# A change to a kernel

A Trainium2 kernel in raw Bass. Each change is traced through the code before it is run; then its result is given, and at the end why.

## The inputs

From the reference program:

~~~python
kernel_name = 'mk_gps_d1_gnn_r8_d618f6'
~~~

The reference program's inputs, by name, type and shape:

~~~text
x: float32 [6250, 256]
src: int32 [200000]
dst: int32 [200000]
edge_weight: float32 [200000]
L0_gnn_W_self: float32 [256, 256]
L0_gnn_W_neighbor: float32 [256, 256]
L0_gnn_bias: float32 [256]
L0_mix_w_qkv: float32 [1536, 256]
L0_mix_w_out: float32 [256, 512]
L0_mix_b_out: float32 [256]
L0_ffn_Wg: float32 [8, 256]
L0_ffn_bg: float32 [8]
L0_ffn_W1: float32 [8, 1024, 256]
L0_ffn_b1: float32 [8, 1024]
L0_ffn_W2: float32 [8, 256, 1024]
L0_ffn_b2: float32 [8, 256]
~~~

## The kernel

This version passes the check below. Parts that the changes do not touch are left out, as marked.

~~~python
import numpy as np
import concourse.bass as bass
from concourse import mybir
# ... lines 4 to 9 stand in the diff
P = 128
NODES = 6250
TILES = -(-NODES // P)
ROWS = TILES * P
D = 256
KD = D // P
EDGES = 200000
GT = 8
RING = 4
# ... lines 19 to 38 stand in the diff
INNER = HEADS * DH
PAIRS = INNER // P
E, H = 8, 1024
HJ = H // P
TOPK = 2
SLOT_TILES = 2 * -(-((ROWS * TOPK + E * (P - 1)) // P) // 2)
# ... lines 45 to 50 left out
INV = 7
# ... lines 52 to 62 left out
        self.tensor, self.at = tensor, 0
    def take(self, *shape, dtype=F32):
        n = int(np.prod(shape))
        view = self.tensor[:, self.at:self.at + n]
        self.at += n
        if dtype != F32:
            view = view.bitcast(dtype)
        if len(shape) == 2:
            view = view.rearrange("p (a b) -> p a b", a=shape[0])
        elif len(shape) == 3:
            view = view.rearrange("p (a b c) -> p a b c", a=shape[0], b=shape[1])
        return view
# ... lines 75 to 77 left out
def over_tiles(eng, body, ring=2):
# ... lines 79 to 84 left out
def over_tiles_lagged(eng, head, both, tail, ring=2):
# ... lines 86 to 99 left out
class Steps:
    def __init__(self, eng, s):
        self.eng, self.s, self.n = eng, s, 0
    def __call__(self, ins):
        ins.then_inc(self.s, 1)
        self.n += 1
        self.eng.wait_ge(self.s, self.n)
def graph_layer(nc, x, src, dst, dst_fwd, dst_rev, ew, w_self, w_nb, gnn_bias, w_q, w_kv, w_o, b_out, w_g, b_g, w_1, b_1, w_2, b_2, out):
    ctx = ExitStack()
    with ctx:
        def sb(name, shape, dt=F32):
            return ctx.enter_context(nc.sbuf_tensor(name, shape, dt))
        def ps(name, cols):
            return ctx.enter_context(nc.psum_tensor(name, [P, cols], F32))
        def sem(name):
            return ctx.enter_context(nc.semaphore(name))
        support_d = nc.dram_tensor("support_d", (ROWS, D), F32).ap()
        xnT_d = nc.dram_tensor("xnT_d", (TILES, P, D), F32).ap()
        xn2_d = nc.dram_tensor("xn2_d", (ROWS, D), F32).ap()
        rows = lambda t: t.rearrange("(t p) d -> p t d", p=P)
        ident = sb("ident", [P, P])
# ... lines 121 to 127 stand in the diff
        xn = sb("xn", [P, DEEP, D])
        xT = sb("xT", [P, 2, KD, P])
        sup = sb("sup", [P, 2, D])
        bias = sb("bias", [P, D])
        bias2 = sb("bias2", [P, D])
        st = sb("st", [P, TILES, 6])
        lnv = sb("lnv", [P, 6, TILES])
        mean, var, rstd, tmpa, tmpb, std = (lnv[:, i, :] for i in range(6))
        gtab = sb("gtab", [1, 2 * (GROUPS + 1)], I32)
# ... lines 137 to 143 stand in the diff
        gidx = sb("gidx", [P, 2], I32)
        sidx = sb("sidx", [P, 2], I32)
        rown = sb("rown", [P, 1])
        ttab = sb("ttab", [1, 1 + SLOT_TILES], I32)
        wg = sb("wg", [P, KD, E])
        bg = sb("bg", [P, E])
        b1T = sb("b1T", [P, E * HJ])
        big = sb("big", [P, 2 * E * HJ * D])
        accs = sb("accs", [P, TILES * D])
# ... lines 153 to 160 stand in the diff
        S = early.take(GT, P)
        wkv = early.take(KD, 2 * INNER)
# ... lines 163 to 183 stand in the diff
        gmax = early.take(GROUPS)
        gcol = early.take(4)
        grow = early.take(8, GROUPS)
        rrow = early.take(3, ROUNDS)
        assert early.at <= at_A
        early.at = at_A
        dfwd = early.take(CHUNKJ * P, dtype=I32)
        drev = early.take(CHUNKJ * P, dtype=I32)
        early.at = at_A
# ... lines 193 to 205 left out
        early.at = KEPT
# ... lines 207 to 211 left out
        dots = early.take(PAIRS, P)
        assert early.at == big.shape[1], early.at
        R = R_[:, :].rearrange("p (r n) -> p r n", n=RCOLS)
        L = xn[:, :, :].rearrange("p a d -> p (a d)")[:, 0:2 * UNROLL * P].rearrange("p (u q) -> p u q", q=P)
        apart = [v.rearrange("p (u q) -> p u q", q=P)[:, 0:UNROLL, :] for v in (
            sup[:, :, :].rearrange("p a d -> p (a d)"), xT[:, :, :, :].rearrange("p a k q -> p (a k q)"))]
        GH = GROUPS // 2
        psA = [ps(f"psA{i}", 512) for i in range(2)]
        psBB = ctx.enter_context(nc.psum_tensor("psBB", [P, 2, 512], F32))
        psB = [psBB[:, i, :] for i in range(2)]
        psC = [ps(f"psC{i}", 512) for i in range(2)]
        psD = ps("psD", 512)
        psE = ps("psE", 512)
        passed = sem("passed")
        def wait_apart(eng, *waits):
            for w, v in waits:
                wait(eng, w, v)
            if any(not isinstance(v, int) for _, v in waits):
# ... lines 230 to 247 stand in the diff
            return v.rearrange("p k n -> p (k n)")
# ... lines 249 to 259 left out
        x_in = [sem(f"x_in{c}") for c in range(7)]
        e_in, w_in, b_in, ed_in = sem("e_in"), sem("w_in"), sem("b_in"), sem("ed_in")
        k_done, k_more = sem("k_done"), sem("k_more")
        v1, v1b, v1c = sem("v1"), sem("v1b"), sem("v1c")
        stats1, std1 = sem("stats1"), sem("std1")
# ... lines 265 to 269 left out
        with nc.Block() as block:
            @block.sync
            def _(sp):
# ... lines 273 to 280 left out
                def store(c):
# ... lines 282 to 285 left out
                    sp.dma_start(support_d[bass.ds(c.t * P, P), :], sup[:, c.s, :]).then_inc(sup_out[c.s], 16)
# ... lines 287 to 291 left out
            def _(pool):
                nc.gpsimd.memset(ident[:, :], 0.0).then_inc(k_done, 1)
                nc.gpsimd.memset(before[:, :], 1.0).then_inc(k_done, 1)
                nc.gpsimd.memset(ones[:, :], 1.0).then_inc(k_done, 1)
                nc.gpsimd.memset(epsc[:, :], EPS).then_inc(k_done, 1)
                nc.gpsimd.iota(iota_i[:, :], pattern=[[1, P]], base=0, channel_multiplier=0).then_inc(k_done, 1)
                pool.wait_ge(k_done, 5)
                nc.gpsimd.affine_select(out=ident[:, :], in_=ident[:, :], compare_op=ALU.not_equal, fill=1.0,
                                        base=0, pattern=[[-1, P]], channel_multiplier=1).then_inc(k_done, 1)
# ... lines 301 to 331 stand in the diff
                    wait_apart(act,
# ... lines 333 to 335 left out
                    nc.scalar.activation(flat(xT[:, c.s, :, :]), psA[c.s][:, 0:D], ACT.Copy).then_inc(xT_ready, 1)
# ... lines 337 to 345 left out
                over_tiles_lagged(act, evacuate, both, take_support)
# ... lines 347 to 360 stand in the diff
                dve.wait_ge(rng_T, 1)
                r = psB[0][0:GH, :].rearrange("g (q p) -> g q p", q=4)
                step(nc.vector.tensor_reduce(gcol[0:GH, 0:2], r[:, 0:2, :], AX.X, ALU.min))
# ... lines 364 to 370 stand in the diff
                rmax, rscan, rall = (rrow[0:1, i, :] for i in range(3))
                step(nc.vector.tensor_reduce(rmax, hi.rearrange("p (r s) -> p r s", s=RING), AX.X, ALU.max))
                step(nc.vector.tensor_tensor_scan(rscan, rmax, rmax, -1.0, ALU.max, ALU.max))
                step(nc.vector.tensor_scalar(rmax, rscan, float(HEAVY), None, ALU.is_lt))
# ... lines 375 to 404 left out
                def norm(c):
                    dve.wait_ge(xn_read, c.t + 1)
                    nc.vector.tensor_scalar(xn[:, c.s, :], acc[:, c.t, :], mean[:, bass.ds(c.t, 1)],
                                            rstd[:, bass.ds(c.t, 1)], ALU.subtract, ALU.mult).then_inc(xn_ready, 1)
                    nc.vector.tensor_tensor(acc[:, c.t, :], acc[:, c.t, :], bias[:, :], ALU.add).then_inc(v1c, 1)
# ... lines 410 to 416 stand in the diff
                for q, v in enumerate((gmin, gmin, gmax, gmax)):
                    half = v[:, (q % 2) * GH:(q % 2 + 1) * GH]
                    last = nc.tensor.transpose(psB[0][0:GH, q * P:(q + 1) * P], half, ident[:, :])
# ... lines 420 to 443 left out
                over_tiles_lagged(pe, turn, both, support)
# ... lines 445 to 467 stand in the diff
                sp.dma_start(wkv, w_kv.rearrange("(k p) d -> p k d", p=P)).then_inc(kw_in, 16)
                def load_x(kt):
# ... lines 470 to 481 stand in the diff
            @block.gpsimd
            def _(pool):
                r0 = pool.value_load(r0tab[0:1, 0:1], min_val=0, max_val=ROUNDS - LIGHT_LEAST)
                HALF = RING * GT // 2
# ... lines 486 to 503 stand in the diff
                                   (group_used, i * RING + s + 1))
                        for t in range(GT):
                            nc.gpsimd.indirect_dma_start(
# ... lines 507 to 541 stand in the diff
                               (kv_mm, kt + 2),
                               (v2k, kt * 2 + 1))
                    for c in range(2):
                        nc.scalar.activation(sq[:, c * INNER:(c + 1) * INNER], psA[c][:, :], ACT.Square).then_inc(kv_sq, 1)
                def root(kt):
                    wait_apart(act, (v2k, kt * 2 + 2))
# ... lines 548 to 580 stand in the diff
                step(nc.vector.tensor_reduce(low(cmin), by_chunk(drev), AX.X, ALU.min))
# ... lines 582 to 596 stand in the diff
                    row = crow[0:1, i, 0:CHUNKP]
# ... lines 598 to 610 left out
                dve.sem_inc(counts, 1)
                dve.wait_ge(counts_row, 1)
                f, c, turns, scan, tmp = (wrow[0:1, i, :] for i in range(5))
# ... lines 614 to 642 left out
                dve.sem_inc(v2k, 1)
                dve.sem_inc(kv_w, 1)
                dve.wait_ge(dots_mm, 1)
                r0 = dve.value_load(r0tab[0:1, 0:1], min_val=0, max_val=ROUNDS - LIGHT_LEAST)
                block_before = dve.alloc_register("block_before")
                dve.reg_mov(block_before, 0)
                def add_sum(n1):
                    b = within(dve.snap(block_before), 0, TILES - 1)
# ... lines 651 to 691 stand in the diff
                               (dots_mm, kt + 1))
                    for c in range(2):
                        nc.vector.tensor_tensor(
                            per_head(kvn[:, c * INNER:(c + 1) * INNER]), per_head(psA[c][:, :]),
# ... lines 696 to 731 stand in the diff
                                            ident[0:CHUNKP, 0:CHUNKP], start=True, stop=True)
# ... lines 733 to 738 left out
                pe.wait_ge(counts, 1)
                for out_, v in ((psD, below), (psE, above)):
                    for j in range(CHUNKJ):
                        last = nc.tensor.matmul(out_[0:1, 0:WINDOWS], ones[0:CHUNKP, 0:1], v[0:CHUNKP, j, :],
# ... lines 743 to 778 stand in the diff
                               (kvn_ready, kt * 2 + 1))
                    for c in range(2):
                        for k in range(KD):
                            last = nc.tensor.matmul(psA[c][:, :], xk[:, k, :], wkv[:, k, c * INNER:(c + 1) * INNER],
# ... lines 783 to 825 stand in the diff
        xl_in = [sem(f"xl_in{s}") for s in range(2)]
        x1_mm, x1_add = sem("x1_mm"), sem("x1_add")
        stats3, std3, x1_out = sem("stats3"), sem("std3"), sem("x1_out")
        xn3_ready, xn3_read, xT3_ready, gate_mm = (sem(n) for n in ("xn3_ready", "xn3_read", "xT3_ready", "gate_mm"))
        gap, gap_exp, chosen, counted = (sem(n) for n in ("gap", "gap_exp", "chosen", "counted"))
        xn2_out = [sem(f"xn2_out{s}") for s in range(DEEP)]
        ew_in, b2_in, tok_ready, dummy_ready = sem("ew_in"), sem("b2_in"), sem("tok_ready"), sem("dummy_ready")
        places, inv_ready, inv_ph, inv_mm = (sem(n) for n in ("places", "inv_ready", "inv_ph", "inv_mm"))
        inv_L_ready = sem("inv_L_ready")
        route = Arena(accs)
        TE = (TILES, E)
        lg, eq, cand, one1, one2, lg2, both_, ta, tb, exc, slot = (route.take(*TE) for _ in range(11))
        m1, m2, i1, gapv, gexp, den = (route.take(TILES) for _ in range(6))
        te, tc, td, base = (route.take(E) for _ in range(4))
# ... lines 840 to 847 left out
        inv.at = max(inv.at, route.at)
        prob, tok1 = inv.take(TOPK, TILES), inv.take(TOPK, TILES)
        hi, lo = inv.take(TOPK, TILES), inv.take(TOPK, TILES)
# ... lines 851 to 855 left out
        with nc.Block() as block:
            @block.sync
            def _(sp):
# ... lines 859 to 884 left out
            def _(pool):
# ... lines 886 to 1276 left out
    def padded(v, n, value=0):
# ... lines 1278 to 1308 left out
~~~

## The check

Each version is built for the chip and then run in the instruction-level simulator with its race detector on. The run must end, and the outputs must be finite and agree with the reference within bounds. A version can fail by a data race, a semaphore race, a deadlock, NaN or inf, wrong values, a read of memory that it has not written, or a refusal by the build. The simulator fills memory that was never written with NaN and refuses most reads of bytes that still belong to an earlier tile. The race detector takes semaphore waits and drains, with what follows from them, as order. Queue order serves between TensorE's matmuls and transposes, except in the row-tile case below; on another engine it does not order a compute instruction's write after an earlier compute instruction's read, whatever the distance. It also counts as data races, when nothing orders them, two engines on one PSUM bank and 32-partition quadrant, reads included; two matmuls from different row tiles of one tiling mode into one bank and quadrant; and two Pool instructions in which different Q7 cores both read or both write the same 16 partitions, the cores being counted from each operand's start partition. A wait on an engine's compute instruction covers its earlier compute instructions. Most reads of SBUF or PSUM bytes last written under another tensor's name are refused, padding included.

## Change 1, to the kernel above

~~~diff
--- before.py
+++ after.py
@@ -4,6 +4,7 @@
 from contextlib import ExitStack
 F32 = mybir.dt.float32
 I32 = mybir.dt.int32
+I16 = mybir.dt.int16
 ALU = mybir.AluOpType
 ACT = mybir.ActivationFunctionType
 AX = mybir.AxisListType
@@ -19,20 +20,25 @@
 GROUPS = RING * -(-EDGES // (P * GT * RING))
 ECOLS = GROUPS * GT
 ROUNDS = GROUPS // RING
-HEAVY = 6
+HEAVY = 5
 WIDE = 4
 WINDOWS = HEAVY * P // WIDE
 PER_BLOCK = P // WIDE
-STEPS = 4
-PER_STEP = PER_BLOCK // STEPS
+PER_TURN = 4
+TURNS = PER_BLOCK // PER_TURN
+GROUPS_TURN = 3
+GROUPS_BLOCK = GROUPS_TURN * TURNS + 2
+KV_BLOCK = TURNS + 1
+KV_TAIL = TILES - HEAVY * KV_BLOCK
 RCOLS = TILES * WIDE
 UNROLL = 3
 CHUNKP = 98
 CHUNKJ = ECOLS // CHUNKP
 assert CHUNKP * CHUNKJ == ECOLS
-LIGHT_LEAST = HEAVY * (STEPS + 1) + 1
+LIGHT_LEAST = -(-(HEAVY * GROUPS_BLOCK + KV_TAIL + 1) // RING)
 STREAM = 7
-assert TILES % STREAM == 0 and TILES == HEAVY * 2 * STEPS + 1
+MASK = 2 ** 20 - 1
+assert TILES % STREAM == 0 and KV_TAIL > 0
 NKEY = TILES * P
 assert ROUNDS % 2 == 1
 HEADS, DH = 8, 64
@@ -121,7 +127,6 @@
         iota = sb("iota", [P, P])
         ones = sb("ones", [P, P])
         before = sb("before", [P, P])
-        blockno = sb("blockno", [P, TILES])
         iota8 = sb("iota8", [P, E])
         iota_i = sb("iota_i", [P, P], I32)
         epsc = sb("epsc", [P, 1])
@@ -137,7 +142,8 @@
         r0tab = sb("r0tab", [1, 1], I32)
         wtab = sb("wtab", [1, 2 * (WINDOWS + 2)], I32)
         zeros = sb("zeros", [P, 1])
-        R_ = sb("R_", [P, 2 * 2 * UNROLL * RCOLS])
+        R_ = sb("R_", [P, 2 * UNROLL * RCOLS])
+        sup_s_ = sb("sup_s_", [P, 3 * D])
         slot_tok = sb("slot_tok", [P, SLOT_TILES + AHEAD], I32)
         slot_out = sb("slot_out", [P, SLOT_TILES], I32)
         slot_p = sb("slot_p", [P, SLOT_TILES])
@@ -153,8 +159,7 @@
         acc = accs[:, :].rearrange("p (t d) -> p t d", d=D)
         early = Arena(big)
         srcs = early.take(ECOLS + 2 * GT, dtype=I32)
-        dloc = early.take(ECOLS)
-        dblk = early.take(ECOLS)
+        dstf = early.take(ECOLS)
         wts = early.take(ECOLS + UNROLL)
         key = early.take(ECOLS + UNROLL)
         nlo = early.take(ECOLS + UNROLL)
@@ -163,21 +168,19 @@
         sq = early.take(2 * INNER)
         kvn = early.take(2 * INNER)
         idxs = early.take(RING * GT, dtype=I32)
-        wm = early.take(GT)
         kvs = early.take(3, 2 * HEADS)
         xk = early.take(KD, P)
         wmean = early.take(KD, 2 * HEADS)
-        wshift = early.take(WINDOWS)
-        iw = early.take(2, RCOLS)
-        iw_base = early.take(RCOLS)
         wfirst = early.take(WINDOWS + 1)
-        sup_s = early.take(STREAM, D)
+        nodes = early.take(TILES * P // 2).bitcast(I16)
+        sup_more = early.take(STREAM - 3, D)
+        sup_s = [sup_s_[:, s * D:(s + 1) * D] for s in range(3)] + [sup_more[:, s, :] for s in range(STREAM - 3)]
         at_G = early.at
         G = early.take(RING, GT, D)
         at_A = early.at
         A = early.take(TILES, P)
         assert early.at <= big.shape[1] - PAIRS * P, early.at
-        dsti = key[:, 0:ECOLS].bitcast(I32)
+        dsti = nlo[:, 0:ECOLS].bitcast(I32)
         early.at = at_G
         wn = early.take(KD, D)
         gmin = early.take(GROUPS)
@@ -230,18 +233,24 @@
                 eng.sem_inc(passed, 1)
         def within(v, low, high):
             return nc.s_assert_within(v, low, high, skip_runtime_bounds_check_because="it follows from the tables")
-        def loaded(eng, words):
+        def loaded(eng, words, *bounds):
             _, values = nc.values_load_multi_w_load_instructions(
-                words, [eng.engine], min_val=0, max_val=2 ** 23)
+                words, [eng.engine], min_val=0, max_val=MASK,
+                skip_runtime_bounds_check_because="the tables hold counts")
             return values
-        def pairs_of(eng, g):
-            first, block0, end = loaded(eng, gtab[0:1, bass.ds(g * 2, 3)])
-            return within(first, 0, GROUPS * TILES), within(block0, 0, TILES - 1), within(end, 1, GROUPS * TILES)
+        def count(eng, v, low, high):
+            return within(eng.snap(v & MASK), low, high)
+        def groups_of(eng, g, n):
+            words = loaded(eng, gtab[0:1, bass.ds(g * 2, 2 * n + 1)])
+            first = [count(eng, v, 0, GROUPS * TILES) for v in words[0::2]]
+            blocks = [within(v, 0, TILES - 1) for v in words[1::2]]
+            return [(first[j], blocks[j], within(first[j + 1], 1, GROUPS * TILES)) for j in range(n)]
         def windows_of(eng, W):
-            pb0, f0, pb1, f1, end0, _, end1 = loaded(eng, wtab[0:1, bass.ds(W * 2, 7)])
+            words = loaded(eng, wtab[0:1, bass.ds(W * 2, 2 * PER_TURN + 3)])
             turns = WINDOWS * ECOLS
-            return [(s, within(a, 0, turns), within(f, 0, ECOLS), within(e, 1, turns))
-                    for s, (a, f, e) in enumerate(((pb0, f0, end0), (pb1, f1, end1)))]
+            begin = [count(eng, v, 0, turns) for v in words[0::2]]
+            return [(j, begin[j], within(words[2 * j + 1], 0, ECOLS), within(begin[j + 2], 1, turns))
+                    for j in range(PER_TURN)]
         def chunk(eng, kk, pb, f, t):
             return within(eng.snap((kk - pb) * UNROLL + f + t), 0, ECOLS + UNROLL - 1)
         def flat(v):
@@ -301,31 +310,27 @@
                 nc.gpsimd.affine_select(out=before[:, :], in_=before[:, :], compare_op=ALU.is_ge, fill=0.0,
                                         base=-1, pattern=[[1, P]], channel_multiplier=-1).then_inc(k_done, 1)
                 nc.gpsimd.tensor_copy(iota[:, :], iota_i[:, :]).then_inc(k_done, 1)
-                nc.gpsimd.tensor_copy(blockno[:, :], iota_i[:, 0:TILES]).then_inc(k_done, 1)
+                pool.wait_ge(k_done, 8)
+                nc.gpsimd.tensor_scalar(iota8[:, :], iota[:, 0:E], -float(E), None, ALU.add).then_inc(k_done, 1)
                 pool.wait_ge(k_done, 9)
-                nc.gpsimd.tensor_scalar(iota8[:, :], iota[:, 0:E], -float(E), None, ALU.add).then_inc(k_done, 1)
-                pool.wait_ge(k_done, 10)
                 nc.gpsimd.iota(wfirst.bitcast(I32), pattern=[[WIDE, WINDOWS + 1]], base=0, channel_multiplier=0).then_inc(k_more, 1)
-                nc.gpsimd.iota(wshift.bitcast(I32), pattern=[[NKEY, HEAVY], [WIDE, PER_BLOCK]], base=0,
-                               channel_multiplier=0).then_inc(k_more, 1)
-                nc.gpsimd.iota(iw_base.bitcast(I32), pattern=[[P, TILES], [1, WIDE]], base=0, channel_multiplier=0).then_inc(k_more, 1)
+                nc.gpsimd.iota(nodes, pattern=[[1, TILES * P]], base=0, channel_multiplier=0).then_inc(k_more, 1)
                 nc.gpsimd.memset(zeros[:, :], 0.0).then_inc(k_more, 1)
                 nc.gpsimd.memset(srcs[:, ECOLS:], 0).then_inc(k_more, 1)
                 nc.gpsimd.memset(wts[:, ECOLS:], 0.0).then_inc(k_more, 1)
                 nc.gpsimd.memset(nlo[:, ECOLS:], 0.0).then_inc(k_more, 1)
+                pool.wait_ge(k_more, 6)
+                nc.gpsimd.tensor_copy(wfirst, wfirst.bitcast(I32)).then_inc(k_more, 1)
                 pool.wait_ge(k_more, 7)
-                for v in (wfirst, wshift, iw_base):
-                    nc.gpsimd.tensor_copy(v, v.bitcast(I32)).then_inc(k_more, 1)
-                pool.wait_ge(k_more, 10)
                 nc.gpsimd.iota(grow[0:1, 7, :].bitcast(I32), pattern=[[1, GROUPS]], base=0, channel_multiplier=0).then_inc(k_more, 1)
-                pool.wait_ge(k_more, 11)
+                pool.wait_ge(k_more, 8)
                 nc.gpsimd.tensor_copy(grow[0:1, 7, :], grow[0:1, 7, :].bitcast(I32)).then_inc(k_more, 1)
             @block.scalar
             def _(act):
                 act.dma_start(bias[:, :], gnn_bias.partition_broadcast(P)).then_inc(b_in, 16)
                 act.dma_start(bias2[:, :], b_out.partition_broadcast(P)).then_inc(b_in, 16)
                 act.sem_inc(xT_ready, 2)
-                act.wait_ge(k_done, 10)
+                act.wait_ge(k_done, 9)
                 act.wait_ge(stats1, 1)
                 nc.scalar.activation(std, var, ACT.Sqrt, bias=epsc[:, :], scale=1.0).then_inc(std1, 1)
                 def evacuate(c):
@@ -347,14 +352,13 @@
             @block.vector
             def _(dve):
                 step = Steps(dve, v1)
-                dve.wait_ge(k_done, 10)
+                dve.wait_ge(k_done, 9)
                 dve.wait_ge(e_in, 16)
-                blk_i, loc_i = dblk.bitcast(I32), dloc.bitcast(I32)
+                blk_i = key[:, 0:ECOLS].bitcast(I32)
                 step(nc.vector.tensor_scalar(blk_i, dsti, 7, None, ALU.arith_shift_right))
-                step(nc.vector.tensor_scalar(loc_i, dsti, P - 1, None, ALU.bitwise_and))
-                step(nc.vector.tensor_copy(dblk, blk_i))
-                step(nc.vector.tensor_copy(dloc, loc_i))
-                by_group = dblk.rearrange("p (g t) -> p g t", t=GT)
+                step(nc.vector.tensor_copy(key[:, 0:ECOLS], blk_i))
+                step(nc.vector.tensor_copy(dstf, dsti))
+                by_group = key[:, 0:ECOLS].rearrange("p (g t) -> p g t", t=GT)
                 step(nc.vector.tensor_reduce(gmin, by_group, AX.X, ALU.min))
                 step(nc.vector.tensor_reduce(gmax, by_group, AX.X, ALU.max))
                 dve.sem_inc(rng_cols, 1)
@@ -364,7 +368,7 @@
                 step(nc.vector.tensor_reduce(gcol[0:GH, 2:4], r[:, 2:4, :], AX.X, ALU.max))
                 dve.sem_inc(rng_red, 1)
                 dve.wait_ge(rng_row, 1)
-                dve.wait_ge(k_more, 12)
+                dve.wait_ge(k_more, 9)
                 lo, hi, cnt, total, zero, big_ = (grow[0:1, i, :] for i in range(6))
                 step(nc.vector.tensor_copy(lo, psB[1][0:1, 0:GROUPS]))
                 step(nc.vector.tensor_copy(hi, psB[1][0:1, GROUPS:2 * GROUPS]))
@@ -410,7 +414,7 @@
                 over_tiles(dve, norm)
             @block.tensor
             def _(pe):
-                pe.wait_ge(k_done, 10)
+                pe.wait_ge(k_done, 9)
                 pe.sem_inc(xn_read, 2)
                 pe.sem_inc(sup_mm, 2)
                 pe.wait_ge(rng_cols, 1)
@@ -445,23 +449,24 @@
         kw_in, xk_in = sem("kw_in"), sem("xk_in")
         idx_ready = sem("idx_ready")
         gathered = [sem(f"gathered{s}") for s in range(RING)]
-        group_used = sem("group_used")
-        v2, v2k, wm_ready, s_ready, s_used, ps_free = (sem(n) for n in (
-            "v2", "v2k", "wm_ready", "s_ready", "s_used", "ps_free"))
+        landed, group_used = sem("landed"), sem("group_used")
+        v2, v2k, s_ready, s_used, ps_free = (sem(n) for n in (
+            "v2", "v2k", "s_ready", "s_used", "ps_free"))
         kv_w, kv_mm, kv_sq, kv_std, kvn_ready, dots_mm = (sem(n) for n in (
             "kv_w", "kv_mm", "kv_sq", "kv_std", "kvn_ready", "dots_mm"))
         reach, reach_row, reach_excl, reach_col, counts, counts_row, tables = (sem(n) for n in (
             "reach", "reach_row", "reach_excl", "reach_col", "counts", "counts_row", "tables"))
-        iw_ready, abs_ready, l_ready, r_ready, lr_used = ([sem(f"{n}{s}") for s in range(2)] for n in (
-            "iw_ready", "abs_ready", "l_ready", "r_ready", "lr_used"))
+        abs_ready, l_ready, r_ready, lr_used = ([sem(f"{n}{s}") for s in range(2)] for n in (
+            "abs_ready", "l_ready", "r_ready", "lr_used"))
         evicted, applied, apply_added = (sem(n) for n in ("evicted", "applied", "apply_added"))
-        gathered_w = [sem(f"gathered_w{s}") for s in range(2)]
+        summed = [sem(f"summed{s}") for s in range(2)]
         sup_in = [sem(f"sup_in{s}") for s in range(STREAM)]
         sup_used = sem("sup_used")
         part = [p[:, 0:RCOLS] for p in (psD, psE)]
         mark = [p[:, RCOLS:RCOLS + 1] for p in (psD, psE)]
         whole = psC[1][:, 0:D]
-        parts_of = [range(0, 13), range(13, 25), range(25, 37), range(37, TILES)]
+        used_mark = psD[:, 511:512]
+        halves = [range(0, 25), range(25, TILES)]
         with nc.Block() as block:
             @block.sync
             def _(sp):
@@ -470,12 +475,15 @@
                     sp.wait_ge(kv_mm, kt + 1)
                     sp.dma_start(flat(xk), xnT_d[bass.ds(kt, 1), :, :].rearrange("a p d -> (a p) d")).then_inc(xk_in, 16)
                 with sp.Fori(0, HEAVY) as b:
-                    with sp.Fori(0, 2 * STEPS) as j:
-                        load_x(b * (2 * STEPS) + j)
-                    for hi in range(TILES):
-                        sp.wait_ge(sup_used, b * TILES + hi + 1)
-                        sp.dma_start(sup_s[:, hi % STREAM, :], support_d[hi * P:(hi + 1) * P, :]).then_inc(sup_in[hi % STREAM], 16)
-                load_x(TILES - 1)
+                    with sp.Fori(0, KV_BLOCK) as j:
+                        load_x(b * KV_BLOCK + j)
+                    with sp.Fori(0, TILES // STREAM) as h:
+                        for s in range(STREAM):
+                            sp.wait_ge(sup_used, b * TILES + h * STREAM + s + 1)
+                            sp.dma_start(sup_s[s],
+                                         support_d[bass.ds(h * (STREAM * P) + s * P, P), :]).then_inc(sup_in[s], 16)
+                with sp.Fori(HEAVY * KV_BLOCK, TILES) as kt:
+                    load_x(kt)
                 sp.wait_ge(xk_in, 16 * TILES)
                 for s in range(STREAM):
                     sp.wait_ge(sup_in[s], 16 * HEAVY * (TILES // STREAM))
@@ -486,18 +494,14 @@
                 def take_sources(r, h):
                     nc.gpsimd.tensor_copy(idxs[:, h * HALF:(h + 1) * HALF],
                                           srcs[:, bass.ds(r * (RING * GT) + h * HALF, HALF)]).then_inc(idx_ready, 1)
+                def tell_landed(s, value):
+                    pool.wait_ge(gathered[s], value)
+                    pool.sem_inc(landed, 1)
                 def gather_round(i, later):
                     for s in range(RING):
                         if s == 1:
-                            if later:
-                                wait_apart(pool,
-                                           (gathered[2], i * (16 * GT)),
-                                           (gathered[3], i * (16 * GT)))
                             take_sources(within(pool.snap(r0 + i), 0, ROUNDS - 1), 1)
                         if s == 3:
-                            wait_apart(pool,
-                                       (gathered[0], i * (16 * GT) + 16 * GT),
-                                       (gathered[1], i * (16 * GT) + 16 * GT))
                             take_sources(within(pool.snap(r0 + i + 1), 0, ROUNDS), 0)
                         wait_apart(pool,
                                    (idx_ready, i * 2 + s // 2 + 1),
@@ -507,35 +511,39 @@
                                 out=G[:, s, t, :], out_offset=None, in_=support_d,
                                 in_offset=bass.IndirectOffsetOnAxis(ap=idxs[:, s * GT + t:s * GT + t + 1], axis=0),
                             ).then_inc(gathered[s], 16)
+                            if t == GT // 2 and s > 0:
+                                tell_landed(s - 1, i * (16 * GT) + 16 * GT)
+                            elif t == GT // 2 and later:
+                                tell_landed(RING - 1, i * (16 * GT))
                 take_sources(r0, 0)
                 gather_round(0, False)
-                with pool.Fori(1, within(pool.snap(ROUNDS - r0), LIGHT_LEAST, ROUNDS)) as i:
+                rounds = within(pool.snap(pool.snap(ROUNDS - r0) & MASK), LIGHT_LEAST, ROUNDS)
+                with pool.Fori(1, rounds) as i:
                     gather_round(i, True)
+                tell_landed(RING - 1, rounds * (16 * GT))
             @block.scalar
             def _(act):
                 act.wait_ge(tables, 1)
-                def select_source(W, s, pb, f, end):
-                    wait_apart(act, (r_ready[s], pb * UNROLL + 1))
-                    nc.scalar.activation(iw[:, s, :], iw_base, ACT.Identity, bias=wshift[:, bass.ds(W + s, 1)],
-                                         scale=1.0).then_inc(iw_ready[s], 1)
+                def select_source(j, pb, f, end):
+                    s = j % 2
                     with act.Fori(pb, end) as kk:
                         for t in range(UNROLL):
                             c = chunk(act, kk, pb, f, t)
-                            wait_apart(act, (l_ready[s], kk * UNROLL + t + 1))
+                            act.wait_ge(l_ready[s], kk * UNROLL + t + 1)
                             nc.scalar.activation(apart[s][:, t, :], iota[:, :], ACT.Abs, bias=nlo[:, bass.ds(c, 1)],
                                                  scale=1.0).then_inc(abs_ready[s], 1)
                         for t in range(UNROLL):
                             wait_apart(act,
                                        (abs_ready[s], kk * UNROLL + t + 1),
-                                       (lr_used[s], kk * UNROLL + t + 1 + UNROLL))
+                                       (lr_used[s], kk * UNROLL + t + 1))
                             nc.scalar.activation(L[:, s * UNROLL + t, :], apart[s][:, t, :], ACT.Relu, bias=ones[:, 0:1],
                                                  scale=-1.0).then_inc(l_ready[s], 1)
-                def evict(b, W, j, s):
+                def evict(b, j, W, place):
                     wait_apart(act,
-                               (gathered_w[s], W // 2 + 1),
+                               (summed[j % 2], (W + j) // 2 + 1),
                                (applied, b + 1))
-                    at = within(act.snap(j * WIDE + s * WIDE), 0, P - WIDE)
-                    nc.scalar.activation(A[:, :, bass.ds(at, WIDE)], part[s].rearrange("p (h d) -> p h d", d=WIDE),
+                    at = within(act.snap(place * (PER_TURN * WIDE) + j * WIDE), 0, P - WIDE)
+                    nc.scalar.activation(A[:, :, bass.ds(at, WIDE)], part[j % 2].rearrange("p (h d) -> p h d", d=WIDE),
                                          ACT.Copy).then_inc(evicted, 1)
                 def square(kt):
                     wait_apart(act,
@@ -548,33 +556,30 @@
                     nc.scalar.activation(kvs[:, 1, :], kvs[:, 0, :], ACT.Sqrt, bias=epsc[:, :],
                                          scale=1.0 / DH).then_inc(kv_std, 1)
                 with act.Fori(0, HEAVY) as b:
-                    with act.Fori(0, STEPS) as j:
-                        for q in range(PER_STEP // 2):
-                            at = j * PER_STEP + 2 * q
-                            W = b * PER_BLOCK + at
-                            kt = b * (2 * STEPS) + j * 2 + q // 2
-                            two = windows_of(act, W)
-                            select_source(W, *two[0])
-                            if q % 2:
-                                root(kt)
-                            select_source(W, *two[1])
-                            if q % 2 == 0:
-                                square(kt)
-                            for s in range(2):
-                                evict(b, W, at, s)
-                square(TILES - 1)
-                root(TILES - 1)
+                    with act.Fori(0, TURNS) as j:
+                        W = b * PER_BLOCK + j * PER_TURN
+                        kt = b * KV_BLOCK + j
+                        four = windows_of(act, W)
+                        for pair in range(PER_TURN // 2):
+                            select_source(*four[2 * pair])
+                            select_source(*four[2 * pair + 1])
+                            (square, root)[pair](kt)
+                            evict(b, 2 * pair, W, j)
+                            evict(b, 2 * pair + 1, W, j)
+                    square(b * KV_BLOCK + TURNS)
+                    root(b * KV_BLOCK + TURNS)
+                with act.Fori(HEAVY * KV_BLOCK, TILES) as kt:
+                    square(kt)
+                    root(kt)
             @block.vector
             def _(dve):
                 step = Steps(dve, v2)
-                dve.sem_inc(group_used, RING - 1)
                 dve.sem_inc(s_used, GT)
                 for free in (s_ready, ps_free, kvn_ready, apply_added):
                     dve.sem_inc(free, 1)
                 for s in range(2):
-                    dve.sem_inc(r_ready[s], 1)
                     dve.sem_inc(l_ready[s], UNROLL)
-                    dve.sem_inc(lr_used[s], 2 * UNROLL)
+                    dve.sem_inc(lr_used[s], UNROLL)
                 by_chunk = lambda v: v[0:CHUNKP, :].rearrange("p (j e) -> p j e", e=P)
                 low = lambda v: v[0:CHUNKP, :]
                 step(nc.vector.tensor_reduce(low(cmax), by_chunk(dfwd), AX.X, ALU.max))
@@ -582,15 +587,15 @@
                 step(nc.vector.tensor_tensor_scan(low(pmax), low(cmax), low(cmax), -1.0, ALU.max, ALU.max))
                 step(nc.vector.tensor_tensor_scan(low(pmin), low(cmin), low(cmin), float(NODES), ALU.min, ALU.min))
                 dve.sem_inc(reach, 1)
-                lo_i, hi_i = nlo[:, 0:ECOLS].bitcast(I32), key[:, 0:ECOLS]
-                step(nc.vector.tensor_scalar(lo_i, srcs[:, 0:ECOLS], P - 1, None, ALU.bitwise_and))
-                step(nc.vector.tensor_copy(hi_i, srcs[:, 0:ECOLS]))
-                step(nc.vector.tensor_copy(nlo[:, 0:ECOLS], lo_i))
-                step(nc.vector.tensor_tensor(key[:, 0:ECOLS], key[:, 0:ECOLS], nlo[:, 0:ECOLS], ALU.subtract))
-                step(nc.vector.tensor_scalar(nlo[:, 0:ECOLS], nlo[:, 0:ECOLS], -1.0, None, ALU.mult))
-                step(nc.vector.tensor_tensor(key[:, 0:ECOLS], key[:, 0:ECOLS], dloc, ALU.add))
-                step(nc.vector.scalar_tensor_tensor(out=key[:, 0:ECOLS], in0=dblk, scalar=float(NKEY), in1=key[:, 0:ECOLS],
+                all_keys, all_lo, all_src = key[:, 0:ECOLS], nlo[:, 0:ECOLS], srcs[:, 0:ECOLS]
+                step(nc.vector.tensor_scalar(all_lo.bitcast(I32), all_src, P - 1, None, ALU.bitwise_and))
+                step(nc.vector.tensor_copy(all_lo, all_lo.bitcast(I32)))
+                step(nc.vector.scalar_tensor_tensor(out=all_keys, in0=all_keys, scalar=float((TILES - 1) * P), in1=dstf,
                                                     op0=ALU.mult, op1=ALU.add))
+                step(nc.vector.scalar_tensor_tensor(out=all_keys, in0=all_src, scalar=1.0, in1=all_keys,
+                                                    op0=ALU.mult, op1=ALU.add))
+                step(nc.vector.tensor_tensor(all_keys, all_keys, all_lo, ALU.subtract))
+                step(nc.vector.tensor_scalar(all_lo, all_lo, -1.0, None, ALU.mult))
                 step(nc.vector.memset(key[:, ECOLS:], -1.0))
                 dve.wait_ge(reach_row, 1)
                 for i, (op, start) in enumerate(((ALU.max, -1.0), (ALU.min, float(NODES)))):
@@ -651,41 +656,36 @@
                     dve.wait_ge(ps_free, n1)
                     nc.vector.tensor_tensor(acc[:, b, :], acc[:, b, :], psBB[:, within(dve.snap(n1 & 1), 0, 1), 0:D],
                                             ALU.add).then_inc(ps_free, 1)
-                def group(i, s):
-                    g = within(dve.snap((r0 + i) * RING + s), 0, GROUPS - 1)
-                    first, block0, end = pairs_of(dve, g)
-                    cols = bass.ds(g * GT, GT)
+                def groups_from(i, n):
+                    g = within(dve.snap(r0 * RING + i), 0, GROUPS - n)
+                    return [(within(dve.snap(g + j), 0, GROUPS - 1), *rest) for j, rest in enumerate(groups_of(dve, g, n))]
+                def select_node(g, first, block0, end):
                     with dve.Fori(first, end) as n:
                         b = within(dve.snap(n - first + block0), 0, TILES - 1)
                         dve.wait_ge(s_ready, n * GT + 1)
-                        nc.vector.scalar_tensor_tensor(
-                            out=wm, in0=dblk[:, cols], scalar=blockno[:, bass.ds(b, 1)],
-                            in1=wts[:, cols], op0=ALU.is_equal, op1=ALU.mult).then_inc(wm_ready, 1)
-                        dve.wait_ge(wm_ready, n + 1)
                         for t in range(GT):
+                            c = bass.ds(g * GT + t, 1)
                             dve.wait_ge(s_used, n * GT + t + 1)
-                            nc.vector.tensor_scalar(
-                                S[:, t, :], iota[:, :], dloc[:, bass.ds(g * GT + t, 1)], wm[:, t:t + 1],
-                                ALU.is_equal, ALU.mult).then_inc(s_ready, 1)
+                            nc.vector.tensor_scalar(S[:, t, :], nodes[:, bass.ds(b * P, P)], dstf[:, c], wts[:, c],
+                                                    ALU.is_equal, ALU.mult).then_inc(s_ready, 1)
                         add_sum(n + 1)
                         dve.reg_mov(block_before, b)
-                    dve.sem_inc(group_used, 1)
-                def select_place(W, s, pb, f, end):
-                    wait_apart(dve, (iw_ready[s], W // 2 + 1))
+                def select_place(place, j, pb, f, end):
+                    s = j % 2
+                    at = within(dve.snap(place * (PER_TURN * WIDE) + j * WIDE), 0, P - WIDE)
+                    places = nodes.rearrange("p (h d) -> p h d", d=P)[:, :, bass.ds(at, WIDE)]
                     with dve.Fori(pb, end) as kk:
-                        half = within(dve.snap(kk & 1), 0, 1)
                         for t in range(UNROLL):
-                            c = chunk(dve, kk, pb, f, t)
-                            wait_apart(dve, (lr_used[s], kk * UNROLL + t + 1))
-                            nc.vector.tensor_scalar(
-                                R[:, bass.ds(half * UNROLL + s * 2 * UNROLL + t, 1), :].rearrange("p a n -> p (a n)"),
-                                iw[:, s, :], key[:, bass.ds(c, 1)], wts[:, bass.ds(c, 1)],
-                                ALU.is_equal, ALU.mult).then_inc(r_ready[s], 1)
+                            c = bass.ds(chunk(dve, kk, pb, f, t), 1)
+                            dve.wait_ge(lr_used[s], kk * UNROLL + t + 1)
+                            nc.vector.tensor_scalar(R[:, s * UNROLL + t, :].rearrange("p (h d) -> p h d", d=WIDE),
+                                                    places, key[:, c], wts[:, c],
+                                                    ALU.is_equal, ALU.mult).then_inc(r_ready[s], 1)
                 def head_sums(kt):
-                    wait_apart(dve, (kv_sq, kt * 2 + 2))
+                    dve.wait_ge(kv_sq, kt * 2 + 2)
                     nc.vector.tensor_reduce(kvs[:, 0, :], per_head(sq), AX.X, ALU.add).then_inc(v2k, 1)
                 def normalise(kt):
-                    wait_apart(dve, (kv_std, kt + 1))
+                    dve.wait_ge(kv_std, kt + 1)
                     nc.vector.reciprocal(kvs[:, 2, :], kvs[:, 1, :]).then_inc(v2k, 1)
                     wait_apart(dve,
                                (v2k, kt * 2 + 3),
@@ -696,36 +696,49 @@
                             kvs[:, 2, c * HEADS:(c + 1) * HEADS].unsqueeze(2).to_broadcast([P, HEADS, DH]),
                             ALU.mult).then_inc(kvn_ready, 1)
                 with dve.Fori(0, HEAVY) as b:
-                    with dve.Fori(0, STEPS) as j:
-                        for q in range(PER_STEP // 2):
-                            W = b * PER_BLOCK + j * PER_STEP + 2 * q
-                            kt = b * (2 * STEPS) + j * 2 + q // 2
-                            for two in windows_of(dve, W):
-                                select_place(W, *two)
-                            if q % 2:
-                                normalise(kt)
-                            group(b * (STEPS + 1) + j, q)
-                            if q % 2 == 0:
-                                head_sums(kt)
-                    for s in range(RING):
-                        group(b * (STEPS + 1) + STEPS, s)
+                    with dve.Fori(0, TURNS) as j:
+                        kt = b * KV_BLOCK + j
+                        four = windows_of(dve, b * PER_BLOCK + j * PER_TURN)
+                        three = groups_from(b * GROUPS_BLOCK + j * GROUPS_TURN, GROUPS_TURN)
+                        select_place(j, *four[0])
+                        select_place(j, *four[1])
+                        head_sums(kt)
+                        select_node(*three[0])
+                        select_place(j, *four[2])
+                        select_place(j, *four[3])
+                        select_node(*three[1])
+                        normalise(kt)
+                        select_node(*three[2])
+                    two = groups_from(b * GROUPS_BLOCK + TURNS * GROUPS_TURN, 2)
+                    head_sums(b * KV_BLOCK + TURNS)
+                    select_node(*two[0])
+                    normalise(b * KV_BLOCK + TURNS)
+                    nc.vector.tensor_scalar(all_keys, all_keys, -float(NKEY), None, ALU.add).then_inc(v2, 1)
+                    select_node(*two[1])
                     dve.wait_ge(applied, b + 2)
                     nc.vector.tensor_tensor(acc[:, b, :], acc[:, b, :], whole, ALU.add).then_inc(apply_added, 1)
-                head_sums(TILES - 1)
-                normalise(TILES - 1)
-                with dve.Fori(LIGHT_LEAST - 1, within(dve.snap(ROUNDS - r0), LIGHT_LEAST, ROUNDS)) as i:
-                    for s in range(RING):
-                        group(i, s)
+                    dve.wait_ge(v2, b + (step.n + 1))
+                with dve.Fori(HEAVY * KV_BLOCK, TILES) as kt:
+                    one = groups_from(kt + HEAVY * (GROUPS_BLOCK - KV_BLOCK), 1)
+                    head_sums(kt)
+                    select_node(*one[0])
+                    normalise(kt)
+                with dve.Fori(HEAVY * GROUPS_BLOCK + KV_TAIL, within(dve.snap((ROUNDS - r0) * RING), LIGHT_LEAST * RING, GROUPS)) as i:
+                    one = groups_from(i, 1)
+                    select_node(*one[0])
                 pairs = dve.value_load(gtab[0:1, 2 * GROUPS:2 * GROUPS + 1], min_val=1, max_val=GROUPS * TILES)
                 dve.wait_ge(s_used, pairs * GT + GT)
                 add_sum(pairs + 1)
                 dve.wait_ge(dots_mm, TILES + 1)
-                step(nc.vector.tensor_copy(flat(dots), psC[0][:, :]))
+                nc.vector.tensor_copy(flat(dots), psC[0][:, :]).then_inc(v2, 1)
+                dve.wait_ge(v2, step.n + HEAVY + 1)
             @block.tensor
             def _(pe):
                 pe.sem_inc(kv_mm, 1)
                 pe.sem_inc(applied, 1)
                 pe.sem_inc(sup_used, STREAM)
+                pe.sem_inc(evicted, 2)
+                pe.sem_inc(group_used, RING)
                 pe.wait_ge(reach, 1)
                 for i, v in enumerate((pmax, pmin)):
                     last = nc.tensor.matmul(psE[0:1, i * CHUNKP:(i + 1) * CHUNKP], v[0:CHUNKP, CHUNKJ - 1:CHUNKJ],
@@ -743,36 +756,37 @@
                                                 start=(j == 0), stop=(j == CHUNKJ - 1))
                 last.then_inc(counts_row, 1)
                 pe.wait_ge(kv_w, 1)
-                pe.sem_inc(evicted, 2)
                 blank = S[:, 0:PAIRS, :].rearrange("p t q -> p (t q)")
                 nought = zeros[:, 0:1]
                 nc.tensor.matmul(psC[0][:, :], ident[:, :], blank, start=True, stop=False).then_inc(dots_mm, 1)
                 r0 = pe.value_load(r0tab[0:1, 0:1], min_val=0, max_val=ROUNDS - LIGHT_LEAST)
-                def group(i, s):
-                    g = within(pe.snap((r0 + i) * RING + s), 0, GROUPS - 1)
-                    first, block0, end = pairs_of(pe, g)
-                    wait_apart(pe, (gathered[s], i * (16 * GT) + 16 * GT))
+                def groups_from(i, n):
+                    g = within(pe.snap(r0 * RING + i), 0, GROUPS - n)
+                    return [(pe.snap(i + j), *rest) for j, rest in enumerate(groups_of(pe, g, n))]
+                def sum_group(i, first, block0, end):
+                    pe.wait_ge(landed, i + 1)
+                    slot = within(pe.snap(i & (RING - 1)), 0, RING - 1)
                     with pe.Fori(first, end) as n:
                         pe.wait_ge(ps_free, n + 1)
                         bank = within(pe.snap(n & 1), 0, 1)
                         for t in range(GT):
                             pe.wait_ge(s_ready, n * GT + t + 2)
-                            nc.tensor.matmul(psBB[:, bank, 0:D], S[:, t, :], G[:, s, t, :],
+                            nc.tensor.matmul(psBB[:, bank, 0:D], S[:, t, :],
+                                             G[:, bass.ds(slot, 1), t, :].rearrange("p a d -> p (a d)"),
                                              start=(t == 0), stop=(t == GT - 1)).then_inc(s_used, 1)
-                def gather_window(W, s, pb, f, end):
-                    wait_apart(pe, (evicted, W + s + 1))
+                    nc.tensor.matmul(used_mark, ident[:, :], nought, start=True, stop=True).then_inc(group_used, 1)
+                def sum_window(W, j, pb, f, end):
+                    s = j % 2
+                    pe.wait_ge(evicted, W + j + 1)
                     nc.tensor.matmul(mark[s], ident[:, :], nought, start=True, stop=False)
                     with pe.Fori(pb, end) as kk:
-                        half = within(pe.snap(kk & 1), 0, 1)
                         for t in range(UNROLL):
                             wait_apart(pe,
                                        (l_ready[s], kk * UNROLL + t + 1 + UNROLL),
-                                       (r_ready[s], kk * UNROLL + t + 2))
-                            nc.tensor.matmul(
-                                part[s], L[:, s * UNROLL + t, :],
-                                R[:, bass.ds(half * UNROLL + s * 2 * UNROLL + t, 1), :].rearrange("p a n -> p (a n)"),
-                                start=False, stop=False).then_inc(lr_used[s], 1)
-                    nc.tensor.matmul(mark[s], ident[:, :], nought, start=False, stop=True).then_inc(gathered_w[s], 1)
+                                       (r_ready[s], kk * UNROLL + t + 1))
+                            nc.tensor.matmul(part[s], L[:, s * UNROLL + t, :], R[:, s * UNROLL + t, :],
+                                             start=False, stop=False).then_inc(lr_used[s], 1)
+                    nc.tensor.matmul(mark[s], ident[:, :], nought, start=False, stop=True).then_inc(summed[s], 1)
                 def keys_values(kt):
                     wait_apart(pe,
                                (xk_in, kt * 16 + 16),
@@ -783,43 +797,57 @@
                                                     start=(k == 0), stop=(k == KD - 1))
                     last.then_inc(kv_mm, 1)
                 def add_dots(kt, stop=False):
-                    wait_apart(pe, (kvn_ready, kt * 2 + 3))
+                    pe.wait_ge(kvn_ready, kt * 2 + 3)
                     for h in range(PAIRS):
                         cols = slice(h * P, (h + 1) * P)
                         last = nc.tensor.matmul(psC[0][:, cols], kvn[:, INNER + h * P:INNER + (h + 1) * P],
                                                 kvn[:, cols], start=False, stop=stop and h == PAIRS - 1)
                     last.then_inc(dots_mm, 1)
                 def apply(b, hi):
-                    wait_apart(pe, (sup_in[hi % STREAM], b * (16 * (TILES // STREAM)) + 16 * (hi // STREAM) + 16))
-                    nc.tensor.matmul(whole, A[:, hi, :], sup_s[:, hi % STREAM, :],
+                    pe.wait_ge(sup_in[hi % STREAM], b * (16 * (TILES // STREAM)) + 16 * (hi // STREAM) + 16)
+                    nc.tensor.matmul(whole, A[:, hi, :], sup_s[hi % STREAM],
                                      start=(hi == 0), stop=(hi == TILES - 1)).then_inc(sup_used, 1)
                 with pe.Fori(0, HEAVY) as b:
-                    with pe.Fori(0, STEPS) as j:
-                        for q in range(PER_STEP // 2):
-                            W = b * PER_BLOCK + j * PER_STEP + 2 * q
-                            kt = b * (2 * STEPS) + j * 2 + q // 2
-                            for two in windows_of(pe, W):
-                                gather_window(W, *two)
-                            if q % 2 == 0:
-                                keys_values(kt)
-                            group(b * (STEPS + 1) + j, q)
-                            if q % 2:
-                                add_dots(kt)
+                    with pe.Fori(0, TURNS) as j:
+                        W = b * PER_BLOCK + j * PER_TURN
+                        kt = b * KV_BLOCK + j
+                        four = windows_of(pe, W)
+                        three = groups_from(b * GROUPS_BLOCK + j * GROUPS_TURN, GROUPS_TURN)
+                        keys_values(kt)
+                        sum_window(W, *four[0])
+                        sum_window(W, *four[1])
+                        sum_group(*three[0])
+                        sum_window(W, *four[2])
+                        sum_window(W, *four[3])
+                        sum_group(*three[1])
+                        add_dots(kt)
+                        sum_group(*three[2])
+                    two = groups_from(b * GROUPS_BLOCK + TURNS * GROUPS_TURN, 2)
+                    keys_values(b * KV_BLOCK + TURNS)
                     wait_apart(pe,
                                (evicted, b * PER_BLOCK + PER_BLOCK + 2),
                                (apply_added, b + 1))
-                    for s in range(RING):
-                        for hi in parts_of[s]:
-                            apply(b, hi)
-                        if s == RING - 1:
-                            pe.wait_ge(sup_used, b * TILES + TILES + STREAM)
-                            pe.sem_inc(applied, 1)
-                        group(b * (STEPS + 1) + STEPS, s)
+                    for hi in halves[0]:
+                        apply(b, hi)
+                    sum_group(*two[0])
+                    for hi in halves[1]:
+                        apply(b, hi)
+                    pe.wait_ge(sup_used, b * TILES + TILES + STREAM)
+                    pe.sem_inc(applied, 1)
+                    add_dots(b * KV_BLOCK + TURNS)
+                    sum_group(*two[1])
+                with pe.Fori(HEAVY * KV_BLOCK, TILES - 1) as kt:
+                    one = groups_from(kt + HEAVY * (GROUPS_BLOCK - KV_BLOCK), 1)
+                    keys_values(kt)
+                    sum_group(*one[0])
+                    add_dots(kt)
+                one = groups_from(HEAVY * GROUPS_BLOCK + KV_TAIL - 1, 1)
                 keys_values(TILES - 1)
-                with pe.Fori(LIGHT_LEAST - 1, within(pe.snap(ROUNDS - r0), LIGHT_LEAST, ROUNDS)) as i:
-                    for s in range(RING):
-                        group(i, s)
+                sum_group(*one[0])
                 add_dots(TILES - 1, True)
+                with pe.Fori(HEAVY * GROUPS_BLOCK + KV_TAIL, within(pe.snap((ROUNDS - r0) * RING), LIGHT_LEAST * RING, GROUPS)) as i:
+                    one = groups_from(i, 1)
+                    sum_group(*one[0])
         m_in, masked, dwo_mm, dwo_ready, m_mm, m_ready = (sem(n) for n in (
             "m_in", "masked", "dwo_mm", "dwo_ready", "m_mm", "m_ready"))
         v3, v3b, v3c = sem("v3"), sem("v3b"), sem("v3c")
~~~

### Trace

1. Hunks in order.
- Constants: HEAVY 6 to 5, `PER_TURN = 4`, `GROUPS_TURN = 3`, `KV_BLOCK`, `KV_TAIL`, LIGHT_LEAST, MASK, I16.
- SBUF: `blockno` goes; `R_` halves; `sup_s_` appears; in the arena dloc, dblk, wm, wshift, iw and iw_base go, dstf, `nodes` (int16) and `sup_more` come; `dsti` moves from key to nlo.
- Table readers: `groups_of`, `windows_of`, `count`.
- Pool constants: k_done now ends at 9, k_more at 9.
- Vector block 1: key holds block numbers, dstf the destinations.
- Semaphores: `landed` and `summed` come; wm_ready, iw_ready and gathered_w go; `used_mark = psD[:, 511:512]`; `halves`.
- Sync: the support stream becomes a runtime loop over `sup_s`.
- Pool gather: `tell_landed`.
- Scalar: select_source without iw; evict by pair.
- Vector: keys are built in other steps and shifted by NKEY per block; `group_used` is no longer incremented here.
- TensorE: `group_used` comes from a one-column matmul; schedule by turn.

2. Numbers: TILES 49, GROUPS 196, ECOLS 1568, ROUNDS 49, WINDOWS 160, TURNS 8, GROUPS_BLOCK 26, KV_BLOCK 9, KV_TAIL 49 - 45 = 4. LIGHT_LEAST = ceil((130 + 4 + 1) / 4) = 34. RCOLS = 196. The arena change in words: -1568 (dloc, dblk to dstf), -8, -192, -392, -196, -32 (wfirst), -768 (sup_s), +3136 (nodes), which sums to -20. Outside it, R_ shrinks by 4704 bytes and sup_s_ takes 3072. Space does not grow.

3. Do the constant counts reach their waits? k_done: five, two affine_selects, the iota copy (8), iota8 (9). k_more: six writes, wait 6, wfirst copy 7, grow iota 8, grow copy 9. The waits of 9 close both.

4. Is `nodes` valid? `nc.gpsimd.iota(nodes, pattern=[[1, TILES * P]]...)` writes 6272 int16 values, largest 6271, below the int16 limit. It lies before `at_G`, so the later reuse at at_G does not touch it. VectorE computes in fp32 and converts integers exactly below 2^24, so `is_equal` against dstf holds.

5. Are keys right? key = blk * 48 * 128 + dst + src - (src & 127) = blk * 6272 + dloc + 128 * hi, which is the old key. `places` holds h * 128 + at + d. After block b each key loses NKEY, so block b+1 lands in 0..6271; others are negative or at least 6272, and the padding -1 never matches. The values agree.

6. Is the in-place key shift ordered after the reads in select_place? Before it, `select_node(*two[0])` waits on `s_ready`, a VectorE count, and on `s_used` from matmuls queued behind the windows; `normalise` waits too. The next block's reads wait on `dve.wait_ge(v2, b + (step.n + 1))`: after b = 0 v2 is step.n + 1, after b = 4 step.n + 5, and the final copy gives step.n + 6 = step.n + HEAVY + 1. This closes.

7. Gathers. Round 0 tells slots 0, 1, 2; each later round tells slot 3 of the previous one, then 0, 1, 2; the tail tells the last. `landed` reaches i + 1 for group i. The fill for round 1 slot 0 needs `group_used` at 5, that is RING = 4 initial plus group 0. Half 1 of idxs is rewritten at s = 1, after slot 3 of the old round was waited at s = 0; half 0 at s = 3, after slot 1 was waited at s = 2. No cycle, no early overwrite.

8. R with one buffer per parity: PE waits `r_ready[s]` at kk * 3 + t + 1, the exact write; the vector side waits `lr_used[s]` at kk * 3 + t + 1 with 3 initial, so matmul kk - 1, t has read. Likewise L waits the same count. Ordered.

9. The new PSUM write: `nc.tensor.matmul(used_mark, ident[:, :], nought, start=True, stop=True).then_inc(group_used, 1)`. used_mark is column 511 of psD, whose 512 fp32 columns fill one 2 KiB bank. `part[0]` is psD[:, 0:196], the same bank, and all four quadrants are written. Does clearing the bank's bits hurt a sum? No: `sum_group` is never called between a window's opening and closing mark, and the next window opens with start=True. The data stay.

10. Who else touches psD then? On ScalarE, `evict` reads `part[j % 2]`, so windows 0 and 2 read psD. First turn, b = 0, j = 0. TensorE order: keys_values(0), sum_window 0 (psD), sum_window 1 (psE), sum_group(three[0]) with its used_mark into psD, sum_window 2. ScalarE order: select_source 0, select_source 1, square(0), evict 0, evict 1. evict 0 waits `summed[0]` at 1, which window 0's closing mark supplies. So evict 0 comes after window 0, but is used_mark after evict 0?

11. Waits before that used_mark. `pe.wait_ge(landed, i + 1)` comes from Pool, which depends on gathers and group_used only. `ps_free` and `s_ready` come from VectorE, whose order is select_place 0 and 1, head_sums(0), select_node(three[0]). head_sums waits `kv_sq` at 2, met by square(0), which stands in front of evict 0 on ScalarE. Nothing there covers evict 0.

12. Does `evicted` help? `pe.wait_ge(evicted, W + j + 1)` with 2 initial: window 0 asks 1, window 1 asks 2, both met by the initial value. Window 2 asks 3, which is evict 0, but it stands after used_mark. In the other direction, evict 0 waits only on window 0's mark and `applied`, not on this used_mark. So TensorE's write and ScalarE's read of psD are unordered both ways. The same recurs with three[1] and three[2] against evict 2.

13. Different columns do not save it: the Trainium skill, on PSUM, says the collision is by bank and 32-partition quadrant, disjoint columns included, and that the hardware does not arbitrate. The check counts such a pair as a data race. In the removed code `group_used` came from `dve.sem_inc(group_used, 1)`, with no PSUM write.

14. Remaining places. apply: 25 + 24 tiles; the stream waits sup_used with 7 initial, and slot hi % 7 matches s. kv counts: 5 * 9 + 4 = 49. Groups: 130 in blocks, 4 in the tail, the rest from 134, at most 196. No deadlock appears.

15. Weighing: keys, counts, space and gather order close. The one fault is used_mark in psD's bank against ScalarE's evict of window 0, with no semaphore path either way from the first turn on. Since the detector goes by order, it should be reported whatever the timing. The forecast is a data race by PSUM bank conflict.

Verdict before the run: it fails with a data race (chance of passing: 6 in 100).

### Result

The version failed with a data race.

~~~text
PsumBankConflict: PSUM bank conflict (core 0): PE WRITE(psD) and the earlier Activation READ(psD) both use PSUM bank 6, partitions 0-31, and nothing orders them: the earlier instruction is Activation instruction #224 and engine PE is only synchronized with Activation instructions through #223.
Prior Instruction I-1174 : ACT Activation out=[dt.float32@big_set:R[Activation_tmp_1172][[32768, 128], [128, 49], [1, 4]]] in=[dt.float32@psD_set:[[512, 128], [1, 196]], 0, 1, 0] func=ActivationFunctionType.Copy  update:S[evicted]++1
Current Instruction I-3682 :  PE Matmult out=[dt.float32@psD_set+511:[[512, 128], [1, 1]]] in=[dt.float32@zeros_set:[[1, 128], [1, 1]], dt.float32@ident_set:[[128, 128], [1, 128]]] start_tensor_calc=True stop_tensor_calc=True tile_size=(128, 128) tile_position=(0, 0)  update:S[group_used]++1
~~~

## Trying a fix

Steps 9 to 13 found this: PE I-3682 is the `used_mark` matmul into `psD+511`, ACT I-1174 the `evict` read of `part[0]`, bank 6. A repair must signal group completion without PSUM; moving the mark to `psE` keeps the race. TensorE can wait on `s_used`, then increment `group_used`.

~~~diff
--- before.py
+++ after.py
@@ -466,5 +466,4 @@
         mark = [p[:, RCOLS:RCOLS + 1] for p in (psD, psE)]
         whole = psC[1][:, 0:D]
-        used_mark = psD[:, 511:512]
         halves = [range(0, 25), range(25, TILES)]
         with nc.Block() as block:
@@ -775,5 +774,6 @@
                                              G[:, bass.ds(slot, 1), t, :].rearrange("p a d -> p (a d)"),
                                              start=(t == 0), stop=(t == GT - 1)).then_inc(s_used, 1)
-                    nc.tensor.matmul(used_mark, ident[:, :], nought, start=True, stop=True).then_inc(group_used, 1)
+                    pe.wait_ge(s_used, end * GT + GT)
+                    pe.sem_inc(group_used, 1)
                 def sum_window(W, j, pb, f, end):
                     s = j % 2
~~~

`s_used` starts at GT and gains GT per pair, so `end * GT + GT` is reached exactly when the group's last matmul has read G. It depends only on TensorE matmuls already issued and the initial count, so no deadlock arises. The same pattern serves `applied`. The extra wait brings slight register risk; a second fault hidden by the first remains the larger risk. Chance of passing: 80 in 100.

The patched version passed the check.

The run confirms the cause and the patch, though the patched version was not run on a chip. It is a cure: no PSUM write is left in the signal, and Pool still learns from TensorE that G has been read. It gives up an overlap, since TensorE now waits for each group's matmuls to complete before it issues what follows. The try's "must signal group completion without PSUM" is too strict: a mark that first waits on `evicted` for the last read of its bank would be ordered after that read too. That version was not run.

## Why change 1 failed

A PSUM access on one engine and an access on another to the same bank and quadrant need a semaphore path between them, disjoint columns included. This is the rule of the Trainium skill's PSUM page and of the check.

In the first kernel `dve.sem_inc(group_used, 1)` wrote no PSUM, and every psD window waited on `evicted` before its opening mark.

Results on a chip could be wrong: the page measures wrong reads and error 1004 when such accesses overlap.

The trace in hindsight. The forecast was right, with the real cause. Steps 10 to 12 decided it: the mark sits between window 1 and window 2, while the wait on 3 comes afterwards.

One slip is in step 11, "depends on gathers and group_used only"; Pool also waits on `idx_ready`, raised by its own copies, which leaves the conclusion standing.

Recounted and correct: the arena sum of -20, LIGHT_LEAST 34, the semaphore ends of 9, and the v2 total of step.n + 6.

Step 4 closes the reuse of `nodes` by `at_G` alone, though `early.at = KEPT` also reuses the arena and KEPT's definition is left out. The patched version, which keeps keys, gathers and `nodes` unchanged, settles those doubts for the check.

To carry over. When a change adds a dummy matmul just to signal completion, find the PSUM bank and quadrants that its output shares. Check that every access by another engine to them is ordered by waits, either before the matmul or after it, whatever the columns.
